# Finer software pipeline for the embedding and the two transformer layers: new tensor-engine, scalar-engine and vector-engine wave orders, embedding evacuation moved to the scalar engine

A Trainium2 kernel in raw Bass, reviewed for correctness before it was run.

## The reference

~~~python
import numpy as np
import jax
import jax.numpy as jnp
def _softmax(x, axis=-1):
    return jax.nn.softmax(x, axis=axis)
def _gelu(x):
    return jax.nn.gelu(x, approximate=True)
def _silu(x):
    return jax.nn.silu(x)
def _sigmoid(x):
    return jax.nn.sigmoid(x)
def _layernorm(x, axis=-1, eps=1e-05):
    m = jnp.mean(x, axis=axis, keepdims=True)
    v = jnp.var(x, axis=axis, keepdims=True)
    return (x - m) / jnp.sqrt(v + eps)
def _scatter_add(tgt, idx, src, axis=0):
    return tgt.at[idx].add(src)
def _segment_sum(src, seg, n):
    return jax.ops.segment_sum(src, seg, n)
kernel_name = 'mk_gnn_preln_d2_gnn_r32_00412c'
def setup_inputs(seed: int=0):
    np.random.seed(seed)
    _w = jnp.asarray
    def _rec_inputs():
        import jax
        import jax.numpy as jnp
        _gk = jax.random.key(seed)
        x = -0.000202 + 1 * jax.random.normal(jax.random.fold_in(_gk, 1), (3125, 128), jnp.float32)
        src = jax.random.randint(jax.random.fold_in(_gk, 2), (50000,), 0, 3125, jnp.int32)
        dst = jax.random.randint(jax.random.fold_in(_gk, 3), (50000,), 0, 3125, jnp.int32)
        _o = jnp.argsort(dst, stable=True)
        src = src[_o]
        dst = dst[_o]
        return (x, src, dst)
    x, src, dst = _rec_inputs()
    def _L0_gnn_setup():
        import jax, jax.numpy as jnp
        import numpy as np
        N_NODES = 50000
        N_EDGES = 25000
        D_IN, D_HID, D_OUT = (128, 256, 128)
        key = jax.random.key(seed)
        ks = jax.random.split(key, 12)
        inp = {'x': jax.random.normal(ks[0], (N_NODES, D_IN), dtype=jnp.float32), 'edge_src': jax.random.randint(ks[1], (N_EDGES,), 0, N_NODES, dtype=jnp.int32), 'edge_dst': jax.random.randint(ks[2], (N_EDGES,), 0, N_NODES, dtype=jnp.int32)}
        def lin(k, fi, fo):
            return jax.random.normal(k, (fi, fo), dtype=jnp.float32) * (1.0 / np.sqrt(fi))
        inp['Ws0'] = lin(ks[3], D_IN, D_HID)
        inp['Wn0'] = lin(ks[4], D_IN, D_HID)
        inp['b0'] = jnp.zeros((D_HID,), jnp.float32)
        inp['Ws1'] = lin(ks[5], D_HID, D_HID)
        inp['Wn1'] = lin(ks[6], D_HID, D_HID)
        inp['b1'] = jnp.zeros((D_HID,), jnp.float32)
        inp['Ws2'] = lin(ks[7], D_HID, D_OUT)
        inp['Wn2'] = lin(ks[8], D_HID, D_OUT)
        inp['b2'] = jnp.zeros((D_OUT,), jnp.float32)
        return inp
    _L0_gnn_all = _L0_gnn_setup()
    _L0_gnn_in = {k: v for k, v in _L0_gnn_all.items() if k in ('Ws0', 'Wn0', 'b0', 'Ws1', 'Wn1', 'b1', 'Ws2', 'Wn2', 'b2')}
    del _L0_gnn_all
    def _L1_gnn_setup():
        import jax, jax.numpy as jnp
        import numpy as np
        N = 50000
        E = 25000
        D = 128
        H = 8
        DH = D // H
        L = 2
        LN_EPS = 1e-05
        def layer_norm(x, w, b):
            m = jnp.mean(x, axis=-1, keepdims=True)
            v = jnp.mean((x - m) ** 2, axis=-1, keepdims=True)
            return (x - m) * jax.lax.rsqrt(v + LN_EPS) * w + b
        key = jax.random.key(seed)
        ks = jax.random.split(key, 16)
        s = 0.05
        def nrm(k, shape):
            return jax.random.normal(k, shape, jnp.float32) * s
        inp = {'h': jax.random.normal(ks[0], (N, D), jnp.float32), 'src': jax.random.randint(ks[1], (E,), 0, N), 'dst': jax.random.randint(ks[2], (E,), 0, N), 'W_emb': nrm(ks[3], (D, D)), 'Wq': nrm(ks[4], (L, D, D)), 'bq': jnp.zeros((L, D), jnp.float32), 'Wk': nrm(ks[5], (L, D, D)), 'bk': jnp.zeros((L, D), jnp.float32), 'Wv': nrm(ks[6], (L, D, D)), 'bv': jnp.zeros((L, D), jnp.float32), 'Wo': nrm(ks[7], (L, D, D)), 'bo': jnp.zeros((L, D), jnp.float32), 'ln1_w': jnp.ones((L, D), jnp.float32), 'ln1_b': jnp.zeros((L, D), jnp.float32), 'Wf1': nrm(ks[8], (L, D, 2 * D)), 'bf1': jnp.zeros((L, 2 * D), jnp.float32), 'Wf2': nrm(ks[9], (L, 2 * D, D)), 'bf2': jnp.zeros((L, D), jnp.float32), 'ln2_w': jnp.ones((L, D), jnp.float32), 'ln2_b': jnp.zeros((L, D), jnp.float32)}
        return inp
    _L1_gnn_all = _L1_gnn_setup()
    _L1_gnn_in = {k: v for k, v in _L1_gnn_all.items() if k in ('W_emb', 'Wq', 'bq', 'Wk', 'bk', 'Wv', 'bv', 'Wo', 'bo', 'ln1_w', 'ln1_b', 'Wf1', 'bf1', 'Wf2', 'bf2', 'ln2_w', 'ln2_b')}
    del _L1_gnn_all
    return {'x': x, 'src': src, 'dst': dst, 'L0_gnn_Ws0': _L0_gnn_in['Ws0'], 'L0_gnn_Wn0': _L0_gnn_in['Wn0'], 'L0_gnn_b0': _L0_gnn_in['b0'], 'L0_gnn_Ws1': _L0_gnn_in['Ws1'], 'L0_gnn_Wn1': _L0_gnn_in['Wn1'], 'L0_gnn_b1': _L0_gnn_in['b1'], 'L0_gnn_Ws2': _L0_gnn_in['Ws2'], 'L0_gnn_Wn2': _L0_gnn_in['Wn2'], 'L0_gnn_b2': _L0_gnn_in['b2'], 'L1_gnn_W_emb': _L1_gnn_in['W_emb'], 'L1_gnn_Wq': _L1_gnn_in['Wq'], 'L1_gnn_bq': _L1_gnn_in['bq'], 'L1_gnn_Wk': _L1_gnn_in['Wk'], 'L1_gnn_bk': _L1_gnn_in['bk'], 'L1_gnn_Wv': _L1_gnn_in['Wv'], 'L1_gnn_bv': _L1_gnn_in['bv'], 'L1_gnn_Wo': _L1_gnn_in['Wo'], 'L1_gnn_bo': _L1_gnn_in['bo'], 'L1_gnn_ln1_w': _L1_gnn_in['ln1_w'], 'L1_gnn_ln1_b': _L1_gnn_in['ln1_b'], 'L1_gnn_Wf1': _L1_gnn_in['Wf1'], 'L1_gnn_bf1': _L1_gnn_in['bf1'], 'L1_gnn_Wf2': _L1_gnn_in['Wf2'], 'L1_gnn_bf2': _L1_gnn_in['bf2'], 'L1_gnn_ln2_w': _L1_gnn_in['ln2_w'], 'L1_gnn_ln2_b': _L1_gnn_in['ln2_b']}
def reference(x, src, dst, L0_gnn_Ws0, L0_gnn_Wn0, L0_gnn_b0, L0_gnn_Ws1, L0_gnn_Wn1, L0_gnn_b1, L0_gnn_Ws2, L0_gnn_Wn2, L0_gnn_b2, L1_gnn_W_emb, L1_gnn_Wq, L1_gnn_bq, L1_gnn_Wk, L1_gnn_bk, L1_gnn_Wv, L1_gnn_bv, L1_gnn_Wo, L1_gnn_bo, L1_gnn_ln1_w, L1_gnn_ln1_b, L1_gnn_Wf1, L1_gnn_bf1, L1_gnn_Wf2, L1_gnn_bf2, L1_gnn_ln2_w, L1_gnn_ln2_b):
    import jax
    import jax.numpy as jnp
    def _L0_gnn_ref(x, edge_src, edge_dst, Ws0, Wn0, b0, Ws1, Wn1, b1, Ws2, Wn2, b2):
        import jax, jax.numpy as jnp
        import numpy as np
        N_NODES = 50000
        N_EDGES = 25000
        D_IN, D_HID, D_OUT = (128, 256, 128)
        n = x.shape[0]
        deg = jax.ops.segment_sum(jnp.ones(edge_dst.shape, x.dtype), edge_dst, num_segments=n)
        inv_deg = jnp.where(deg > 0, 1.0 / jnp.maximum(deg, 1.0), 0.0)[:, None]
        def sage_conv(h, Ws, Wn, b):
            agg = jax.ops.segment_sum(h[edge_src], edge_dst, num_segments=n)
            h_neigh = agg * inv_deg
            return h @ Ws + h_neigh @ Wn + b
        h = jax.nn.relu(sage_conv(x, Ws0, Wn0, b0))
        h = jax.nn.relu(sage_conv(h, Ws1, Wn1, b1))
        h = jax.nn.relu(sage_conv(h, Ws2, Wn2, b2))
        return h
    def _L1_gnn_ref(h, src, dst, W_emb, Wq, bq, Wk, bk, Wv, bv, Wo, bo, ln1_w, ln1_b, Wf1, bf1, Wf2, bf2, ln2_w, ln2_b):
        import jax, jax.numpy as jnp
        import numpy as np
        N = 50000
        E = 25000
        D = 128
        H = 8
        DH = D // H
        L = 2
        LN_EPS = 1e-05
        def layer_norm(x, w, b):
            m = jnp.mean(x, axis=-1, keepdims=True)
            v = jnp.mean((x - m) ** 2, axis=-1, keepdims=True)
            return (x - m) * jax.lax.rsqrt(v + LN_EPS) * w + b
        n = h.shape[0]
        scale = 1.0 / np.sqrt(DH)
        h = h @ W_emb
        for l in range(L):
            q = (h @ Wq[l] + bq[l]).reshape(n, H, DH)
            k = (h @ Wk[l] + bk[l]).reshape(n, H, DH)
            v = (h @ Wv[l] + bv[l]).reshape(n, H, DH)
            s = jnp.einsum('ehd,ehd->eh', k[src], q[dst]) * scale
            s = jnp.exp(jnp.clip(s, -5.0, 5.0))
            wV = jax.ops.segment_sum(v[src] * s[:, :, None], dst, num_segments=n)
            z = jax.ops.segment_sum(s, dst, num_segments=n)
            attn = (wV / (z[:, :, None] + 1e-06)).reshape(n, D)
            hx = layer_norm(h + attn @ Wo[l] + bo[l], ln1_w[l], ln1_b[l])
            ffn = jax.nn.relu(hx @ Wf1[l] + bf1[l]) @ Wf2[l] + bf2[l]
            h = layer_norm(hx + ffn, ln2_w[l], ln2_b[l])
        return h
    h = jnp.maximum(_layernorm(x, axis=-1), 0.0)
    x = x + _L0_gnn_ref(h, src, dst, L0_gnn_Ws0, L0_gnn_Wn0, L0_gnn_b0, L0_gnn_Ws1, L0_gnn_Wn1, L0_gnn_b1, L0_gnn_Ws2, L0_gnn_Wn2, L0_gnn_b2)
    h = jnp.maximum(_layernorm(x, axis=-1), 0.0)
    x = x + _L1_gnn_ref(h, src, dst, L1_gnn_W_emb, L1_gnn_Wq, L1_gnn_bq, L1_gnn_Wk, L1_gnn_bk, L1_gnn_Wv, L1_gnn_bv, L1_gnn_Wo, L1_gnn_bo, L1_gnn_ln1_w, L1_gnn_ln1_b, L1_gnn_Wf1, L1_gnn_bf1, L1_gnn_Wf2, L1_gnn_bf2, L1_gnn_ln2_w, L1_gnn_ln2_b)
    return x
_drawn_inputs = setup_inputs
def setup_inputs(seed=0):
    import zlib
    import numpy as np
    out = dict(_drawn_inputs(seed))
    spreads = {'L0_gnn_b0': (0.0, 0.1),
     'L0_gnn_b1': (0.0, 0.1),
     'L0_gnn_b2': (0.0, 0.1),
     'L1_gnn_bq': (0.0, 0.8),
     'L1_gnn_bk': (0.0, 0.8),
     'L1_gnn_bv': (0.0, 0.1),
     'L1_gnn_bo': (0.0, 0.1),
     'L1_gnn_ln1_w': (1.0, 0.2),
     'L1_gnn_ln1_b': (0.0, 0.1),
     'L1_gnn_bf1': (0.0, 0.1),
     'L1_gnn_bf2': (0.0, 0.1),
     'L1_gnn_ln2_w': (1.0, 0.2),
     'L1_gnn_ln2_b': (0.0, 0.1)}
    factors = {'L1_gnn_Wq': 5.936, 'L1_gnn_Wk': 5.595}
    for name, (base, spread) in spreads.items():
        noise = np.random.default_rng([zlib.crc32(name.encode()), seed]).standard_normal(out[name].shape)
        drawn = base * np.exp(spread * noise) if base else spread * noise
        out[name] = jnp.asarray(drawn.astype(out[name].dtype))
    for name, factor in factors.items():
        out[name] = (out[name] * factor).astype(out[name].dtype)
    return out
~~~

## The kernel before

This version passed the check below.

Parts that the change does not touch are left out, as marked.

~~~python
import concourse.bass as bass
import numpy as np
from concourse import mybir
from contextlib import ExitStack
def gnn_kernel(nc, x, src, dst, Ws0, Wn0, b0, Ws1, Wn1, b1, Ws2, Wn2, b2, W_emb, Wq, bq, Wk, bk, Wv, bv,
               Wo, bo, ln1_w, ln1_b, Wf1, bf1, Wf2, bf2, ln2_w, ln2_b, out):
    fp32 = mybir.dt.float32
    i32 = mybir.dt.int32
    ALU = mybir.AluOpType
    ACT = mybir.ActivationFunctionType
    AX = mybir.AxisListType.X
    DVE, PE, POOL, SP = (mybir.EngineType.DVE, mybir.EngineType.PE, mybir.EngineType.Pool, mybir.EngineType.SP)
    ds = bass.ds
    NODES, D = x.shape
    EDGES = src.shape[0]
    HID = Ws0.shape[1]
    LAYERS = Wq.shape[0]
    HEADS = 8
    DH = D // HEADS
    P = 128
    NT = 125
    TILES = NODES // NT
    GROUP = 4
    GR = [(t, min(t + GROUP, TILES)) for t in range(0, TILES, GROUP)]
    NG = len(GR)
    ETILES = -(-EDGES // P)
    CH = -(-ETILES // P)
    BLOCK = 8
    DEEP = 4
    RING = DEEP * BLOCK
    AHEAD = DEEP - 1
    STEPS = -(-(ETILES + TILES - 1) // RING) * RING
    ITERS = STEPS // RING
    BLOCKS = STEPS // BLOCK
    SAGE = 3
    WMAX = HID + 1
    MW = D + HEADS
    PAD_DST = NODES
    NCOLS = NODES + 1
    CHECK = EDGES // NT
    BANKS = -(-NCOLS // 512)
    EPS = 1e-5
    Z_EPS = 1e-6
    SPLIT = NT // 16 * 16
    rows_w = nc.dram_tensor("rows_w", [NODES, HID], fp32, kind="Internal").ap()
    rows_n = nc.dram_tensor("rows_n", [NODES, D], fp32, kind="Internal").ap()
    rows_w_t = rows_w.rearrange("(t p) w -> p t w", p=NT)
    rows_n_t = rows_n.rearrange("(t p) w -> p t w", p=NT)
    sorted_dst = nc.dram_tensor("sorted_dst", [ETILES * P, 1], i32, kind="Internal").ap()
    sorted_src = nc.dram_tensor("sorted_src", [ETILES * P, 1], i32, kind="Internal").ap()
    x_t = x.rearrange("(t p) w -> p t w", p=NT)
    out_t = out.rearrange("(t p) w -> p t w", p=NT)
    with ExitStack() as ctx:
        def sb(name, shape, dt=fp32):
            return ctx.enter_context(nc.sbuf_tensor(name, shape, dt))
        def sem(name):
            return ctx.enter_context(nc.semaphore(name))
# ... lines 58 to 66 left out
        S = sb("S", [NT, TILES, HID])
# ... lines 68 to 141 left out
        iota_int = prod[:, :, :].rearrange("p j n -> p (j n)")[:, 0:STEPS].bitcast(i32)
        ps = ctx.enter_context(nc.psum_tensor("ps", [P, 8, 512], fp32))
        flat = ps[:, :, :].rearrange("p b n -> p (b n)")
        def is_unsorted(engine):
            return nc.values_load_multi_w_load_instructions(
                unsorted[0:1, 0:1], engines=(engine,), min_val=0, max_val=EDGES,
                skip_runtime_bounds_check_because="a count of edges")[1][0] > 0
        def psT(n, tiles):
            return ps[:, n % 2, 0:tiles * NT].rearrange("p (j n) -> p j n", j=tiles)
        def psM(n, w, tiles):
            o = 1024 + 1024 * (n % 3)
            return flat[0:NT, o:o + tiles * w].rearrange("p (j n) -> p j n", j=tiles)
        psOT = flat[0:NT, 0:BLOCK * P].rearrange("p (j n) -> p j n", j=BLOCK)
        psQ = flat[:, 1024:1024 + BLOCK * D].rearrange("p (j n) -> p j n", j=BLOCK)
        def psA(j):
            return ps[0:NT, 4 + j // 2, (j % 2) * MW:(j % 2 + 1) * MW]
        def node_tiles(engine, first_step):
            return nc.values_load_multi_w_load_instructions(
                step_tile[0:1, ds(first_step, BLOCK)], engines=(engine,), min_val=0, max_val=TILES - 1,
                skip_runtime_bounds_check_because="step_tile is built in range")[1]
        def waves(*stages):
            return [(name, w - lag) for w in range(NG + max(lag for _, lag in stages))
                    for name, lag in stages if 0 <= w - lag < NG]
        LAYER_WAVES = []
        for l in range(LAYERS):
            st = [(f"o{l}", 0), (f"f{l}", 1)]
            if l + 1 < LAYERS:
                st.append((f"kv{l + 1}", 2))
            LAYER_WAVES.append(waves(*st))
        ENTRY_WAVES = waves(("emb", 0), ("kv0", 1))
        T_PARTS = {"n0": ["t0"], "n1": ["t1a", "t1b"], "n2": ["t2a", "t2b"], "emb": ["te"]}
        for l in range(LAYERS):
            T_PARTS[f"kv{l}"] = [f"th{l}"]
            T_PARTS[f"o{l}"] = [f"ta{l}"]
            T_PARTS[f"f{l}"] = [f"tx{l}", f"f1a{l}", f"f1b{l}"]
        M_ORDER, T_ORDER = [], []
        for s in range(SAGE):
            T_ORDER += [(t, g) for g in range(NG) for t in T_PARTS[f"n{s}"]]
            M_ORDER += [(f"n{s}", g) for g in range(NG)] + [(f"s{s}", g) for g in range(NG)]
        plan = [ENTRY_WAVES + [("q0", g) for g in range(NG)]]
        for l in range(LAYERS):
            plan.append(LAYER_WAVES[l] + ([(f"q{l + 1}", g) for g in range(NG)] if l + 1 < LAYERS else []))
        for part in plan:
            for name, g in part:
                T_ORDER += [(t, g) for t in T_PARTS.get(name, [])]
                M_ORDER.append((name, g))
        LN_ORDER = [("x", g) for g in range(NG)] + [("x2", g) for g in range(NG)]
        for l in range(LAYERS):
            LN_ORDER += waves((f"hx{l}", 0), (f"h{l}", 1))
        LN_UNIT = {u: n for n, u in enumerate(LN_ORDER)}
        M_UNIT = {u: n for n, u in enumerate(M_ORDER)}
        T_UNIT = {u: n for n, u in enumerate(T_ORDER)}
        ROW_STAGES = [("n0", HID), ("n1", HID), ("n2", D)] + [(f"kv{l}", 2 * D) for l in range(LAYERS)]
        def stored(s, g):
            per = len(range(g % 2, NG, 2))
            return (s * per + g // 2 + 1) * 32
        def row(v):
            return v.rearrange("(a n) -> a n", a=1).to_broadcast([NT, v.shape[0]])
        def column(v):
            return v.rearrange("(p a) -> p a", a=1)
        VECTORS = 16 * 15 * LAYERS
        BK, BV, BQ, BO, BF2, W_LN1, B_LN1, W_LN2, B_LN2 = range(9)
# ... lines 204 to 270 left out
        def _(sp):
            sp.dma_start(row_int[:, 0:CHECK], dst.rearrange("(p e) -> p e", e=CHECK)).then_inc(rows_loaded, 16)
            sp.wait_ge(edges_padded, 3)
            sp.dma_start(row_int[0:NT - 1, CHECK:CHECK + 1],
                         dst[CHECK:EDGES].rearrange("(p e) -> p e", e=CHECK)[:, 0:1],
                         allow_slow_non_contiguous=True).then_inc(rows_loaded, 16)
            def load_edges(arrays, loaded):
                full = EDGES // P
# ... lines 279 to 302 left out
            for name, w in ROW_STAGES:
                dram = rows_n_t if w == D else rows_w_t
                for g, (t0, t1) in enumerate(GR):
                    sp.wait_ge(m_evac, 3 + M_UNIT[(name, g)] + 1)
                    for lo, hi in ((0, SPLIT), (SPLIT, NT)):
                        sp.dma_start(dram[lo:hi, t0:t1, :],
# ... lines 309 to 315 left out
        def _(pool):
# ... lines 317 to 332 left out
            affines = [0]
            def affine(o, a, weight, bias, tiles):
                affines[0] += 1
                pool.tensor_tensor(o, a, weight.unsqueeze(1).to_broadcast([NT, tiles, D]), ALU.mult)\
# ... lines 337 to 339 left out
            def residual_feed_forward(l):
                for g, (t0, t1) in enumerate(GR):
                    pool.wait_ge(hx_ready, l * NG + g + 1)
                    affine(y[:, t0:t1, :], hx[:, t0:t1, :], brow[:, l, W_LN1, :], brow[:, l, BF2, :], t1 - t0)\
                        .then_inc(hx_biased, 1)
            for s, (name, w) in enumerate(ROW_STAGES):
# ... lines 346 to 349 left out
                elif s < SAGE:
                    pool.wait_ge(t_done, T_UNIT[(f"t{s}b", NG - 1)] + 1)
                elif s == SAGE:
                    pool.wait_ge(x_summed, 1)
                else:
                    pool.wait_ge(y_ready, NG * (2 + s - SAGE))
                pool.memset(acc_flat[:, :], 0.0).then_inc(acc_zeroed, 1)
                for b in range(2):
                    pool.wait_ge(rows_stored[b], stored(s, max(g for g in range(NG) if g % 2 == b)))
                rows = rows_n if w == D else rows_w
                with pool.Fori(0, ITERS) as it:
# ... lines 361 to 369 left out
                if s == SAGE - 1:
                    pool.wait_ge(vectors_loaded, VECTORS)
                    for l in range(LAYERS):
                        pool.tensor_tensor(brow[:, l, BF2, :], brow[:, l, BF2, :], brow[:, l, B_LN1, :], ALU.add)\
                            .then_inc(rows_added, 1)
                        if l > 0:
                            pool.tensor_tensor(brow[:, l, BO, :], brow[:, l, BO, :], brow[:, l - 1, B_LN2, :],
                                               ALU.add).then_inc(rows_added, 1)
                    pool.wait_ge(rows_added, 2 * LAYERS - 1)
                if s >= SAGE:
                    l = s - SAGE
# ... lines 381 to 393 left out
        def _(act):
            def load_layer(parts):
                for a, b in parts:
                    act.dma_start(a, b).then_inc(layer_w_loaded, 16)
            def attention_in(l):
                return ((Wqkv[:, 0, :], Wk[l]), (Wqkv[:, 1, :], Wv[l]), (Wqkv[:, 2, :], Wq[l]))
            def attention_out(l):
                return ((Wo_s[:, :], Wo[l]), (Wf1_s[:, :], Wf1[l]),
                        (Wf2_s[:, :, :], Wf2[l].rearrange("(k p) n -> p k n", p=P)))
            def evac_t(name, g):
                n = T_UNIT[(name, g)]
                t0, t1 = GR[g]
                act.wait_ge(t_done, n + 1)
                if name[:2] == "f1":
                    l, c = int(name[3:]), "ab".index(name[2])
                    if (l, g) > (0, 1):
                        act.wait_ge(m_done, M_UNIT[(f"f{l}", g - 2) if g >= 2 else (f"f{l - 1}", NG - 2 + (g + NG) % 2)] + 1)
                    act.activation(fT[:, c, g % 2, 0:t1 - t0, :], psT(n, t1 - t0), ACT.Relu,
                                   bias=bf1_col[:, l, c:c + 1]).then_inc(t_evac, 1)
                elif name[:2] == "tx" or name[:2] == "th" and name != "th0":
                    l, k = (int(name[2:]), 0) if name[:2] == "tx" else (int(name[2:]) - 1, 2)
                    act.activation(hT[:, 0, t0:t1, :], psT(n, t1 - t0), ACT.Identity, scale=ln_col[:, l, k:k + 1],
                                   bias=ln_col[:, l, k + 1:k + 2]).then_inc(t_evac, 1)
                else:
                    k = 1 if name[-1] == "b" else 0
                    func = ACT.Relu if name[:2] in ("t0", "t1", "t2", "te") else ACT.Copy
                    act.activation(hT[:, k, t0:t1, :], psT(n, t1 - t0), func).then_inc(t_evac, 1)
            def evac_part(stages):
                for t, g in T_ORDER:
                    if t in stages:
                        evac_t(t, g)
            def std(unit, g):
                t0, t1 = GR[g]
                act.wait_ge(var_ready, LN_UNIT[(unit, g)] + 1)
                act.activation(rstd[:, t0:t1], mean_var[:, t0:t1, 1], ACT.Sqrt, bias=eps_col[:, 0:1])\
                   .then_inc(std_ready, 1)
            act.wait_ge(eps_ready, 1)
            for w in range(NG + 1):
                if w < NG:
                    std("x", w)
                if w > 0:
                    evac_t("t0", w - 1)
            vectors = []
            for l in range(LAYERS):
                for k, v in enumerate((bk, bv, bq, bo, bf2, ln1_w, ln1_b, ln2_w, ln2_b)):
                    vectors.append((brow[:, l, k, :], row(v[l])))
# ... lines 440 to 444 left out
            for a, b in vectors:
                act.dma_start(a, b).then_inc(vectors_loaded, 16)
            load_layer(attention_in(0) + attention_out(0))
            def lay_indices(used, count, blk, first_step):
                act.wait_ge(used, count)
                act.sem_inc(act_step, 1)
                act.copy(idx_ring[:, blk % DEEP, :], step_src[:, ds(first_step, BLOCK)]).then_inc(idx_ready, 1)
            act.wait_ge(table_ready, 1)
            for blk in range(AHEAD):
                lay_indices(block_free, blk + 1, blk, blk * BLOCK)
            for s in range(SAGE):
                if s > 0:
                    evac_part((f"t{s}a", f"t{s}b"))
                with act.Fori(0, ITERS) as it:
                    for blk in range(DEEP):
                        lay_indices(block_free, s * BLOCKS + it * DEEP + blk + DEEP, blk + AHEAD,
                                    it * RING + (blk + AHEAD) * BLOCK)
            for w in range(NG + 1):
                if w < NG:
                    std("x2", w)
                    evac_t("te", w)
                if w > 0:
                    evac_t("th0", w - 1)
            for l in range(LAYERS):
                if l > 0:
                    act.wait_ge(m_done, M_UNIT[(f"f{l - 1}", NG - 1)] + 1)
                    load_layer(attention_out(l))
                if l + 1 < LAYERS:
                    act.wait_ge(m_done, M_UNIT[(f"q{l}", NG - 1)] + 1)
                    load_layer(attention_in(l + 1))
                act.wait_ge(oT_done, l * (BLOCKS + 1) + 1)
                act.activation(onehotT[:, :, :], psOT, ACT.Copy).then_inc(oT_evac, 1)
                with act.Fori(0, ITERS) as it:
                    for blk in range(DEEP):
                        n = l * BLOCKS + it * DEEP + blk
                        lay_indices(msg_ready, n + 1, blk + AHEAD, it * RING + (blk + AHEAD) * BLOCK)
                        act.wait_ge(clip_done, n + 1)
                        act.wait_ge(onehot_free, SAGE * BLOCKS + n - 1 + DEEP)
                        act.activation(msg[:, blk % 2, :, D:MW], clipped[:, :, :], ACT.Exp).then_inc(exp_done, 1)
                        act.wait_ge(oT_done, n + l + 2)
                        act.wait_ge(q_done, n + l + 1)
                        act.activation(onehotT[:, :, :], psOT, ACT.Copy).then_inc(oT_evac, 1)
                for w in range(NG + 2):
                    if w < NG:
                        evac_t(f"ta{l}", w)
                    if 0 <= w - 1 < NG:
                        std(f"hx{l}", w - 1)
                    if 0 <= w - 2 < NG:
                        std(f"h{l}", w - 2)
                    if 0 <= w - 1 < NG:
                        for t in (f"tx{l}", f"f1a{l}", f"f1b{l}"):
                            evac_t(t, w - 1)
                    if l + 1 < LAYERS and 0 <= w - 2 < NG:
                        evac_t(f"th{l + 1}", w - 2)
        @block.tensor
        def _(pe):
            pe.sem_inc(block_free, DEEP)
            pe.sem_inc(msg_ready, 1)
            pe.sem_inc(onehot_free, DEEP)
            pe.sem_inc(added, 2)
            pe.sem_inc(t_evac, 2)
            pe.sem_inc(m_evac, 3)
            def transposes(name, g, src_tile):
                n = T_UNIT[(name, g)]
                t0, t1 = GR[g]
                pe.wait_ge(t_evac, n + 1)
                for t in range(t0, t1):
                    last = pe.transpose(psT(n, t1 - t0)[:, t - t0, :], src_tile(t), ident[0:NT, 0:NT])
                last.then_inc(t_done, 1)
            def products(name, g, w, kk, operand, weight, reads=None):
                n = M_UNIT[(name, g)]
                t0, t1 = GR[g]
                pe.wait_ge(m_evac, n + 1)
                if reads:
                    pe.wait_ge(t_evac, 2 + T_UNIT[(reads, g)] + 1)
                for t in range(t0, t1):
                    for k in range(kk):
                        last = pe.matmul(psM(n, w, t1 - t0)[:, t - t0, :], operand(k, t), weight(k),
                                         start=k == 0, stop=k == kk - 1)
                last.then_inc(m_done, 1)
            def hT_tile(k, t):
                return hT[:, k, t, :]
            def sage_steps(s, w):
                with pe.Fori(0, ITERS) as it:
                    for blk in range(DEEP):
                        pe.wait_ge(onehot_ready, s * BLOCKS + it * DEEP + blk + 1)
                        for j in range(BLOCK):
# ... lines 532 to 535 left out
                            pe.matmul(ps[0:NT, j % 2, 0:w], onehot[:, blk, j, :], slots[:, b, 0:w],
                                      start=True, stop=True).then_inc(summed, 1)
                        pe.wait_ge(summed, s * STEPS + it * RING + (blk + 1) * BLOCK)
                        pe.sem_inc(block_free, 1)
# ... lines 540 to 550 left out
            with pe.If(is_unsorted(PE)):
# ... lines 552 to 558 left out
                with pe.Fori(0, ETILES) as t:
                    pe.wait_ge(match_ready, t + (ETILES + 2))
                    sum_matches()
                    pe.matmul(ps[:, 7, 0:P], ones[:, :], diag, start=True, stop=True).then_inc(match_summed, 1)
            table_1, table_2 = 3, 5
            pe.wait_ge(y_ready, 1)
            for g in range(NG):
                pe.wait_ge(y_ready, g + 1)
                transposes("t0", g, lambda t: y[:, t, :])
                if g == 0:
                    pe.wait_ge(w_loaded, 7 * 16)
                if g < table_1:
                    products("n0", g, HID, 1, hT_tile, lambda k: W0[:, 0, :], "t0")
            pe.wait_ge(t_evac, 2 + NG)
            for g in range(table_1, NG):
                if g == table_1:
# ... lines 575 to 578 left out
                if g == table_2:
                    pe.wait_ge(picks_ready, 1)
                    for n in range(2):
                        for c in range(CH):
                            last = pe.matmul(ps[:, n, 0:STEPS], edge_f[:, n * CH + c, :], hit[:, c, :],
                                             start=c == 0, stop=c == CH - 1)
                        last.then_inc(rows_picked, 1)
                products("n0", g, HID, 1, hT_tile, lambda k: W0[:, 0, :], "t0")
            for g in range(NG):
                products("s0", g, HID, 1, hT_tile, lambda k: W0[:, 1, :])
            pe.wait_ge(table_ready, 1)
            sage_steps(0, HID + 1)
            for s, W, w in ((1, W1, HID), (2, W2, D)):
                for g in range(NG + 1):
                    if g < NG:
                        pe.wait_ge(comb_ready, (s - 1) * NG + g + 1)
                        for k in range(2):
                            transposes(f"t{s}{'ab'[k]}", g, lambda t: acc[0:NT, t, k * P:(k + 1) * P])
                    if g > 0:
                        products(f"n{s}", g - 1, w, 2, hT_tile, lambda k: W[:, 0, k, :], f"t{s}b")
                for g in range(NG):
                    products(f"s{s}", g, w, 2, hT_tile, lambda k: W[:, 1, k, :])
                pe.wait_ge(t_evac, 2 + T_UNIT[(f"t{s}b", NG - 1)] + 1)
                sage_steps(s, w)
            def node_wave(name, g):
                stage, l = (name, 0) if name == "emb" else (name[:-1], int(name[-1]))
                if stage == "emb":
                    pe.wait_ge(y_ready, NG + g + 1)
                    transposes("te", g, lambda t: y[:, t, :])
                    products(name, g, D, 1, hT_tile, lambda k: We[:, :], "te")
                elif stage == "kv":
                    pe.wait_ge(h_ready, l * NG + g + 1)
                    if g == 0:
                        pe.wait_ge(layer_w_loaded, 16 * (6 if l == 0 else 6 * l + 3))
                    transposes(f"th{l}", g, lambda t: h[:, t, :])
                    products(name, g, 2 * D, 1, hT_tile,
                             lambda k: Wqkv[:, 0:2, :].rearrange("p a n -> p (a n)"), f"th{l}")
                elif stage == "q":
                    products(name, g, D, 1, hT_tile, lambda k: Wqkv[:, 2, :])
                elif stage == "o":
                    pe.wait_ge(y_ready, (2 + l) * NG + g + 1)
                    if g == 0:
                        pe.wait_ge(layer_w_loaded, 16 * (6 * (l + 1) + (3 if l + 1 < LAYERS else 0)))
                    transposes(f"ta{l}", g, lambda t: y[:, t, :])
                    products(name, g, D, 1, hT_tile, lambda k: Wo_s[:, :], f"ta{l}")
                elif stage == "f":
                    pe.wait_ge(hx_ready, l * NG + g + 1)
                    transposes(f"tx{l}", g, lambda t: hx[:, t, :])
                    t0, t1 = GR[g]
                    for c in range(2):
                        n = T_UNIT[(f"f1{'ab'[c]}{l}", g)]
                        pe.wait_ge(t_evac, max(n + 1, 2 + T_UNIT[(f"tx{l}", g)] + 1))
                        last = pe.matmul(ps[:, n % 2, 0:(t1 - t0) * NT], Wf1_s[:, c * P:(c + 1) * P],
                                         hT[:, 0, t0:t1, :].rearrange("p t n -> p (t n)"), start=True, stop=True)
                        last.then_inc(t_done, 1)
                    products(name, g, D, 2, lambda k, t: fT[:, k, g % 2, t - t0, :], lambda k: Wf2_s[:, k, :],
                             f"f1b{l}")
            for name, g in plan[0]:
                node_wave(name, g)
            for l in range(LAYERS):
                pe.wait_ge(m_evac, 3 + M_UNIT[(f"q{l}", NG - 1)] + 1)
                def transpose_onehots(blk):
                    for j in range(BLOCK):
                        last = pe.transpose(psOT[:, j, :], onehot[:, blk, j, :], ident[:, :])
                    last.then_inc(oT_done, 1)
                def pick_queries(tiles):
                    for j in range(BLOCK):
                        last = pe.matmul(psQ[:, j, :], onehotT[:, j, :],
                                         q[:, ds(tiles[j], 1), :].rearrange("p a n -> p (a n)"),
                                         start=True, stop=True)
                    last.then_inc(q_done, 1)
                pe.wait_ge(onehot_ready, (SAGE + l) * BLOCKS + 1)
# ... lines 651 to 653 left out
                with pe.Fori(0, ITERS) as it:
                    for blk in range(DEEP):
                        n = l * BLOCKS + it * DEEP + blk
                        tiles = node_tiles(PE, it * RING + (blk + 1) * BLOCK)
                        pe.wait_ge(onehot_ready, SAGE * BLOCKS + n + 2)
                        transpose_onehots((blk + 1) % DEEP)
                        pe.wait_ge(oT_evac, n + l + 2)
                        pe.wait_ge(prod_done, n + 1)
                        pick_queries(tiles)
                        pe.wait_ge(msg_ready, n + 2)
                        for j in range(BLOCK):
                            if j % 2 == 0:
                                pe.wait_ge(added, 2 + SAGE * STEPS + n * BLOCK + j + 2 - BLOCK)
                            pe.matmul(psA(j), onehot[:, blk, j, :], msg[:, blk % 2, j, :],
                                      start=True, stop=True).then_inc(summed, 1)
                        pe.wait_ge(summed, SAGE * STEPS + n * BLOCK + BLOCK)
                        pe.sem_inc(onehot_free, 1)
                pe.wait_ge(oT_evac, (l + 1) * (BLOCKS + 1))
                for name, g in plan[1 + l]:
                    node_wave(name, g)
        @block.vector
        def _(dve):
            chain = [0]
            def link(ins):
                chain[0] += 1
                ins.then_inc(dve_order, 1)
                dve.wait_ge(dve_order, chain[0])
            def bc(ap, shape):
                return ap.to_broadcast(shape)
            def norm_stats(g, src_tile):
                tiles = range(*GR[g])
                for t in tiles:
                    last = dve.bn_stats(stats[:, t, :], src_tile(t))
                link(last)
                for t in tiles:
                    last = dve.bn_aggr(mean_var[:, t, :], stats[:, t, :])
                last.then_inc(var_ready, 1)
            def norm_apply(unit, g, src_tile, dest_tile, weight=None, addend=None):
                tiles = range(*GR[g])
                t0, t1 = GR[g]
                dve.wait_ge(std_ready, LN_UNIT[(unit, g)] + 1)
# ... lines 695 to 707 left out
                return last
            def evac(name, g, dest, w, addend=None, row_stage=None):
                n = M_UNIT[(name, g)]
                t0, t1 = GR[g]
# ... lines 712 to 716 left out
                if addend is None:
                    dve.tensor_copy(dest, psM(n, w, t1 - t0)).then_inc(m_evac, 1)
                else:
                    dve.tensor_tensor(dest, psM(n, w, t1 - t0), addend, ALU.add).then_inc(m_evac, 1)
            def row_of(ap, g, w):
                t0, t1 = GR[g]
                return bc(ap.unsqueeze(1), [NT, t1 - t0, w])
            def build_onehots(blk, first_step):
                return dve.tensor_tensor(
                    onehot[:, blk, :, :],
                    bc(iota_f[:, 0:NT].unsqueeze(1), [P, BLOCK, NT]),
                    bc(step_dst[:, ds(first_step, BLOCK)].unsqueeze(2), [P, BLOCK, NT]), ALU.is_equal)
            def add_block(tiles, bank, w, count, waited=1, sums=1):
                for j in range(BLOCK):
                    if sums == 1:
# ... lines 732 to 811 left out
            dve.wait_ge(falls_summed, 1)
            dve.tensor_copy(unsorted[:, :], ps[0:1, 0, 0:1]).then_inc(order_known, 1)
            dve.wait_ge(order_known, 1)
            with dve.If(is_unsorted(DVE)):
                sort_edges()
            dve.wait_ge(x_loaded, 32)
            for g in range(NG + 1):
                if g < NG:
                    norm_stats(g, lambda t: xs[:, t, :])
                if g > 0:
                    norm_apply("x", g - 1, lambda t: xs[:, t, :], lambda t: y[:, t, :]).then_inc(y_ready, 1)
            dve.wait_ge(edges_loaded, 6 * 16)
            for n in range(2):
# ... lines 825 to 864 left out
            dve.tensor_scalar(deg_pos[:, :], deg, 0.0, None, ALU.is_gt)
            link(dve.tensor_scalar(inv_deg[:, :], deg, 1.0, None, ALU.max))
            link(dve.reciprocal(inv_deg[:, :], inv_deg[:, :]))
            link(dve.tensor_tensor(inv_deg[:, :], inv_deg[:, :], deg_pos[:, :], ALU.mult))
            for s, w, bias in ((1, HID, bias_s[:, 1, :]), (2, D, bias_n[:, :])):
                for g in range(NG):
                    combine(g, HID).then_inc(comb_ready, 1)
                for g in range(NG):
                    evac(f"n{s}", g, None, w, None, s)
                for g, (t0, t1) in enumerate(GR):
                    evac(f"s{s}", g, S[:, t0:t1, 0:w], w, row_of(bias, g, w))
                dve.wait_ge(m_evac, 3 + M_UNIT[(f"s{s}", NG - 1)] + 1)
                sage_steps(s, w)
            def node_out(name, g):
                t0, t1 = GR[g]
                n = M_UNIT[(name, g)]
                stage, l = (name, 0) if name == "emb" else (name[:-1], int(name[-1]))
                if stage == "emb":
                    evac(name, g, h[:, t0:t1, :], D)
                    dve.wait_ge(m_evac, 3 + n + 1)
                    dve.sem_inc(h_ready, 1)
                elif stage == "kv":
                    evac(name, g, None, 2 * D,
                         row_of(brow[:, l, BK:BV + 1, :].rearrange("p a n -> p (a n)"), g, 2 * D), SAGE + l)
                elif stage == "q":
                    evac(name, g, q[:, t0:t1, :], D, row_of(brow[:, l, BQ, :], g, D))
                elif stage == "o":
                    dve.wait_ge(h_biased, l * NG + g + 1)
                    evac(name, g, hx[:, t0:t1, :], D, h[:, t0:t1, :])
                    dve.wait_ge(m_evac, 3 + n + 1)
                    norm_stats(g, lambda t: hx[:, t, :])
                elif stage == "f":
                    dve.wait_ge(hx_biased, l * NG + g + 1)
                    evac(name, g, h[:, t0:t1, :], D, y[:, t0:t1, :])
                    dve.wait_ge(m_evac, 3 + n + 1)
                    norm_stats(g, lambda t: h[:, t, :])
            def hx_out(l, g):
                norm_apply(f"hx{l}", g, lambda t: hx[:, t, :], lambda t: hx[:, t, :]).then_inc(hx_ready, 1)
            def h_out(l, g):
                if l + 1 < LAYERS:
                    norm_apply(f"h{l}", g, lambda t: h[:, t, :], lambda t: h[:, t, :]).then_inc(h_ready, 1)
                else:
                    dve.wait_ge(x_biased, 1)
                    norm_apply(f"h{l}", g, lambda t: h[:, t, :], lambda t: y[:, t, :],
                               brow[:, l, W_LN2, :], lambda t: xs[:, t, :]).then_inc(out_ready, 1)
            dve.wait_ge(vectors_loaded, VECTORS)
            for w in range(NG + 2):
                if w < NG:
                    t0, t1 = GR[w]
                    link(combine(w, D))
                    link(dve.scalar_tensor_tensor(xs[:, t0:t1, :], acc[0:NT, t0:t1, 0:D], 0.0, xs[:, t0:t1, :],
                                                  ALU.max, ALU.add))
                    norm_stats(w, lambda t: xs[:, t, :])
                if 0 < w <= NG:
                    node_out("emb", w - 1)
                if w < NG:
                    norm_apply("x2", w, lambda t: xs[:, t, :], lambda t: y[:, t, :]).then_inc(y_ready, 1)
                if w == NG:
                    dve.sem_inc(x_summed, 1)
                if w > 1:
                    node_out("kv0", w - 2)
            for g in range(NG):
                node_out("q0", g)
            dve.sem_inc(prod_done, 1)
            for l in range(LAYERS):
                first = (SAGE + l) * STEPS
                dve.wait_ge(m_evac, 3 + M_UNIT[(f"q{l}", NG - 1)] + 1)
                dve.wait_ge(acc_zeroed, SAGE + l + 1)
                def attention_block(m, it_plus, blk, first_step, add_before):
# ... lines 934 to 960 left out
                with dve.Fori(0, ITERS - 1) as it:
                    for k in range(1, DEEP + 1):
                        attention_block(m0 + it * DEEP + k, it + (1 if k < DEEP else 2), k % DEEP,
                                        it * RING + k * BLOCK, True)
                for k in range(1, DEEP):
                    attention_block(m0 + BLOCKS - DEEP + k, ITERS, k, STEPS - RING + k * BLOCK, True)
                add_block(node_tiles(DVE, STEPS - BLOCK), psA, MW, first + STEPS - BLOCK, 2, 2)
                dve.wait_ge(added, 2 + first + STEPS)
                def normalise(g):
                    t0, t1 = GR[g]
                    link(dve.tensor_tensor(acc2[0:NT, t0:t1, 0, :], acc2[0:NT, t0:t1, 0, :], acc2[0:NT, t0:t1, 1, :],
                                           ALU.add))
                    link(dve.tensor_scalar(zr[:, t0:t1, :], acc2[0:NT, t0:t1, 0, D:MW], Z_EPS, None, ALU.add))
                    link(dve.reciprocal(zr[:, t0:t1, :], zr[:, t0:t1, :]))
                    dve.tensor_tensor(
                        y[:, t0:t1, :].rearrange("p t (h e) -> p t h e", h=HEADS),
                        acc2[0:NT, t0:t1, 0, 0:D].rearrange("p t (h e) -> p t h e", h=HEADS),
                        bc(zr[:, t0:t1, :].unsqueeze(3), [NT, t1 - t0, HEADS, DH]), ALU.mult).then_inc(y_ready, 1)
                for w in range(NG + 3):
                    if 0 <= w - 1 < NG:
                        node_out(f"o{l}", w - 1)
                    if w < NG:
                        normalise(w)
                    if 0 <= w - 1 < NG:
                        hx_out(l, w - 1)
                    if 0 <= w - 2 < NG:
                        node_out(f"f{l}", w - 2)
                    if l + 1 < LAYERS and 0 <= w - 3 < NG:
                        node_out(f"kv{l + 1}", w - 3)
                    if 0 <= w - 2 < NG:
                        h_out(l, w - 2)
                if l + 1 < LAYERS:
                    for g in range(NG):
                        node_out(f"q{l + 1}", g)
_INS = ['x', 'src', 'dst', 'L0_gnn_Ws0', 'L0_gnn_Wn0', 'L0_gnn_b0', 'L0_gnn_Ws1', 'L0_gnn_Wn1', 'L0_gnn_b1',
        'L0_gnn_Ws2', 'L0_gnn_Wn2', 'L0_gnn_b2', 'L1_gnn_W_emb', 'L1_gnn_Wq', 'L1_gnn_bq', 'L1_gnn_Wk', 'L1_gnn_bk',
        'L1_gnn_Wv', 'L1_gnn_bv', 'L1_gnn_Wo', 'L1_gnn_bo', 'L1_gnn_ln1_w', 'L1_gnn_ln1_b', 'L1_gnn_Wf1',
        'L1_gnn_bf1', 'L1_gnn_Wf2', 'L1_gnn_bf2', 'L1_gnn_ln2_w', 'L1_gnn_ln2_b']
_OUTS = [((3125, 128), 'float32')]
def kernel(**inputs):
# ... lines 1001 to 1006 left out
    for name in _INS:
        a = _np.ascontiguousarray(inputs[name])
        arrays[f"in_{name}_dram"] = a
        args.append(nc.dram_tensor(f"in_{name}_dram", a.shape, _mybir.dt.from_np(a.dtype), kind="ExternalInput").ap())
    for i, (shape, dtype) in enumerate(_OUTS):
        dt = _mybir.dt.from_np(_np.dtype(dtype))
        args.append(nc.dram_tensor(f"out_{i}_dram", shape, dt, kind="ExternalOutput").ap())
# ... lines 1014 to 1017 left out
~~~

## The change

The per-stage waves are split into single tensor-engine units (transposes, feed-forward halves, products), so each unit is issued when its input is about to be ready and a transpose no longer sits directly in front of the product that waits for it. One list, `PLAN`, now yields both `T_ORDER` and `M_ORDER`, and the scalar and vector engines follow the same order. The embedding product goes into the two transpose banks through `psE`, and the scalar engine copies it to `h`, which takes that work off the vector engine. In the layers the vector engine normalises attention one group ahead and runs the second layer norm two groups behind the first.

~~~diff
--- before.py
+++ after.py
@@ -147,8 +147,10 @@
                 unsorted[0:1, 0:1], engines=(engine,), min_val=0, max_val=EDGES,
                 skip_runtime_bounds_check_because="a count of edges")[1][0] > 0
         def psT(n, tiles):
             return ps[:, n % 2, 0:tiles * NT].rearrange("p (j n) -> p j n", j=tiles)
+        def psE(n, tiles):
+            return ps[0:NT, n % 2, 0:tiles * D].rearrange("p (j n) -> p j n", j=tiles)
         def psM(n, w, tiles):
             o = 1024 + 1024 * (n % 3)
             return flat[0:NT, o:o + tiles * w].rearrange("p (j n) -> p j n", j=tiles)
         psOT = flat[0:NT, 0:BLOCK * P].rearrange("p (j n) -> p j n", j=BLOCK)
@@ -161,34 +163,25 @@
                 skip_runtime_bounds_check_because="step_tile is built in range")[1]
         def waves(*stages):
             return [(name, w - lag) for w in range(NG + max(lag for _, lag in stages))
                     for name, lag in stages if 0 <= w - lag < NG]
-        LAYER_WAVES = []
+        PLAN = [waves(("te", 0), ("th0", 1), ("emb", 0), ("kv0", 1)) + [("q0", g) for g in range(NG)]]
         for l in range(LAYERS):
-            st = [(f"o{l}", 0), (f"f{l}", 1)]
-            if l + 1 < LAYERS:
-                st.append((f"kv{l + 1}", 2))
-            LAYER_WAVES.append(waves(*st))
-        ENTRY_WAVES = waves(("emb", 0), ("kv0", 1))
-        T_PARTS = {"n0": ["t0"], "n1": ["t1a", "t1b"], "n2": ["t2a", "t2b"], "emb": ["te"]}
-        for l in range(LAYERS):
-            T_PARTS[f"kv{l}"] = [f"th{l}"]
-            T_PARTS[f"o{l}"] = [f"ta{l}"]
-            T_PARTS[f"f{l}"] = [f"tx{l}", f"f1a{l}", f"f1b{l}"]
+            more = l + 1 < LAYERS
+            PLAN.append(waves(
+                (f"ta{l}", 0), (f"tx{l}", 1), (f"f{l}", 2), (f"o{l}", 0), (f"f1a{l}", 1),
+                *([(f"th{l + 1}", 3)] if more else []), (f"f1b{l}", 1), *([(f"kv{l + 1}", 3)] if more else []))
+                + ([(f"q{l + 1}", g) for g in range(NG)] if more else []))
+        T_NAMES = ("te", "th", "emb", "ta", "tx", "f1a", "f1b")
         M_ORDER, T_ORDER = [], []
         for s in range(SAGE):
-            T_ORDER += [(t, g) for g in range(NG) for t in T_PARTS[f"n{s}"]]
+            T_ORDER += [(t, g) for g in range(NG) for t in (("t0",) if s == 0 else (f"t{s}a", f"t{s}b"))]
             M_ORDER += [(f"n{s}", g) for g in range(NG)] + [(f"s{s}", g) for g in range(NG)]
-        plan = [ENTRY_WAVES + [("q0", g) for g in range(NG)]]
-        for l in range(LAYERS):
-            plan.append(LAYER_WAVES[l] + ([(f"q{l + 1}", g) for g in range(NG)] if l + 1 < LAYERS else []))
-        for part in plan:
-            for name, g in part:
-                T_ORDER += [(t, g) for t in T_PARTS.get(name, [])]
-                M_ORDER.append((name, g))
+        for name, g in sum(PLAN, []):
+            (T_ORDER if name.startswith(T_NAMES) else M_ORDER).append((name, g))
         LN_ORDER = [("x", g) for g in range(NG)] + [("x2", g) for g in range(NG)]
         for l in range(LAYERS):
-            LN_ORDER += waves((f"hx{l}", 0), (f"h{l}", 1))
+            LN_ORDER += waves((f"h{l}", 2), (f"hx{l}", 0))
         LN_UNIT = {u: n for n, u in enumerate(LN_ORDER)}
         M_UNIT = {u: n for n, u in enumerate(M_ORDER)}
         T_UNIT = {u: n for n, u in enumerate(T_ORDER)}
         ROW_STAGES = [("n0", HID), ("n1", HID), ("n2", D)] + [(f"kv{l}", 2 * D) for l in range(LAYERS)]
@@ -413,8 +406,10 @@
                 elif name[:2] == "tx" or name[:2] == "th" and name != "th0":
                     l, k = (int(name[2:]), 0) if name[:2] == "tx" else (int(name[2:]) - 1, 2)
                     act.activation(hT[:, 0, t0:t1, :], psT(n, t1 - t0), ACT.Identity, scale=ln_col[:, l, k:k + 1],
                                    bias=ln_col[:, l, k + 1:k + 2]).then_inc(t_evac, 1)
+                elif name == "emb":
+                    act.activation(h[:, t0:t1, :], psE(n, t1 - t0), ACT.Copy).then_inc(t_evac, 1)
                 else:
                     k = 1 if name[-1] == "b" else 0
                     func = ACT.Relu if name[:2] in ("t0", "t1", "t2", "te") else ACT.Copy
                     act.activation(hT[:, k, t0:t1, :], psT(n, t1 - t0), func).then_inc(t_evac, 1)
@@ -464,8 +459,10 @@
                     std("x2", w)
                     evac_t("te", w)
                 if w > 0:
                     evac_t("th0", w - 1)
+                if w < NG:
+                    evac_t("emb", w)
             for l in range(LAYERS):
                 if l > 0:
                     act.wait_ge(m_done, M_UNIT[(f"f{l - 1}", NG - 1)] + 1)
                     load_layer(attention_out(l))
@@ -483,20 +480,17 @@
                         act.activation(msg[:, blk % 2, :, D:MW], clipped[:, :, :], ACT.Exp).then_inc(exp_done, 1)
                         act.wait_ge(oT_done, n + l + 2)
                         act.wait_ge(q_done, n + l + 1)
                         act.activation(onehotT[:, :, :], psOT, ACT.Copy).then_inc(oT_evac, 1)
-                for w in range(NG + 2):
-                    if w < NG:
-                        evac_t(f"ta{l}", w)
-                    if 0 <= w - 1 < NG:
-                        std(f"hx{l}", w - 1)
-                    if 0 <= w - 2 < NG:
-                        std(f"h{l}", w - 2)
-                    if 0 <= w - 1 < NG:
-                        for t in (f"tx{l}", f"f1a{l}", f"f1b{l}"):
-                            evac_t(t, w - 1)
-                    if l + 1 < LAYERS and 0 <= w - 2 < NG:
-                        evac_t(f"th{l + 1}", w - 2)
+                for w in range(NG + 3):
+                    for name, g in ((f"ta{l}", w), (f"tx{l}", w - 1), (f"h{l}", w - 2), (f"f1a{l}", w - 1),
+                                    (f"hx{l}", w), (f"th{l + 1}", w - 3), (f"f1b{l}", w - 1)):
+                        if not 0 <= g < NG:
+                            continue
+                        if name[0] == "h":
+                            std(name, g)
+                        elif name != f"th{LAYERS}":
+                            evac_t(name, g)
         @block.tensor
         def _(pe):
             pe.sem_inc(block_free, DEEP)
             pe.sem_inc(msg_ready, 1)
@@ -599,43 +593,56 @@
                 for g in range(NG):
                     products(f"s{s}", g, w, 2, hT_tile, lambda k: W[:, 1, k, :])
                 pe.wait_ge(t_evac, 2 + T_UNIT[(f"t{s}b", NG - 1)] + 1)
                 sage_steps(s, w)
-            def node_wave(name, g):
-                stage, l = (name, 0) if name == "emb" else (name[:-1], int(name[-1]))
-                if stage == "emb":
+            def node_unit(name, g):
+                t0, t1 = GR[g]
+                stage, l = (name, 0) if name in ("te", "emb") else (name[:-1], int(name[-1]))
+                if stage == "te":
                     pe.wait_ge(y_ready, NG + g + 1)
                     transposes("te", g, lambda t: y[:, t, :])
-                    products(name, g, D, 1, hT_tile, lambda k: We[:, :], "te")
+                elif stage == "emb":
+                    n = T_UNIT[(name, g)]
+                    pe.wait_ge(t_evac, max(n + 1, 2 + T_UNIT[("te", g)] + 1))
+                    for t in range(t0, t1):
+                        last = pe.matmul(psE(n, t1 - t0)[:, t - t0, :], hT[:, 0, t, :], We[:, :],
+                                         start=True, stop=True)
+                    last.then_inc(t_done, 1)
+                elif stage == "th":
+                    if l == 0:
+                        pe.wait_ge(t_evac, 2 + T_UNIT[("emb", g)] + 1)
+                    else:
+                        pe.wait_ge(h_ready, (l - 1) * NG + g + 1)
+                    transposes(name, g, lambda t: h[:, t, :])
                 elif stage == "kv":
-                    pe.wait_ge(h_ready, l * NG + g + 1)
                     if g == 0:
                         pe.wait_ge(layer_w_loaded, 16 * (6 if l == 0 else 6 * l + 3))
-                    transposes(f"th{l}", g, lambda t: h[:, t, :])
                     products(name, g, 2 * D, 1, hT_tile,
                              lambda k: Wqkv[:, 0:2, :].rearrange("p a n -> p (a n)"), f"th{l}")
                 elif stage == "q":
                     products(name, g, D, 1, hT_tile, lambda k: Wqkv[:, 2, :])
+                elif stage == "ta":
+                    pe.wait_ge(y_ready, (2 + l) * NG + g + 1)
+                    transposes(name, g, lambda t: y[:, t, :])
                 elif stage == "o":
-                    pe.wait_ge(y_ready, (2 + l) * NG + g + 1)
                     if g == 0:
                         pe.wait_ge(layer_w_loaded, 16 * (6 * (l + 1) + (3 if l + 1 < LAYERS else 0)))
-                    transposes(f"ta{l}", g, lambda t: y[:, t, :])
                     products(name, g, D, 1, hT_tile, lambda k: Wo_s[:, :], f"ta{l}")
+                elif stage == "tx":
+                    pe.wait_ge(hx_ready, l * NG + g + 1)
+                    transposes(name, g, lambda t: hx[:, t, :])
+                elif stage in ("f1a", "f1b"):
+                    c = "ab".index(stage[2])
+                    n = T_UNIT[(name, g)]
+                    pe.wait_ge(t_evac, max(n + 1, 2 + T_UNIT[(f"tx{l}", g)] + 1))
+                    pe.matmul(ps[:, n % 2, 0:(t1 - t0) * NT], Wf1_s[:, c * P:(c + 1) * P],
+                              hT[:, 0, t0:t1, :].rearrange("p t n -> p (t n)"), start=True, stop=True)\
+                        .then_inc(t_done, 1)
                 elif stage == "f":
-                    pe.wait_ge(hx_ready, l * NG + g + 1)
-                    transposes(f"tx{l}", g, lambda t: hx[:, t, :])
-                    t0, t1 = GR[g]
-                    for c in range(2):
-                        n = T_UNIT[(f"f1{'ab'[c]}{l}", g)]
-                        pe.wait_ge(t_evac, max(n + 1, 2 + T_UNIT[(f"tx{l}", g)] + 1))
-                        last = pe.matmul(ps[:, n % 2, 0:(t1 - t0) * NT], Wf1_s[:, c * P:(c + 1) * P],
-                                         hT[:, 0, t0:t1, :].rearrange("p t n -> p (t n)"), start=True, stop=True)
-                        last.then_inc(t_done, 1)
                     products(name, g, D, 2, lambda k, t: fT[:, k, g % 2, t - t0, :], lambda k: Wf2_s[:, k, :],
                              f"f1b{l}")
-            for name, g in plan[0]:
-                node_wave(name, g)
+            for name, g in PLAN[0]:
+                node_unit(name, g)
             for l in range(LAYERS):
                 pe.wait_ge(m_evac, 3 + M_UNIT[(f"q{l}", NG - 1)] + 1)
                 def transpose_onehots(blk):
                     for j in range(BLOCK):
@@ -668,10 +675,10 @@
                                       start=True, stop=True).then_inc(summed, 1)
                         pe.wait_ge(summed, SAGE * STEPS + n * BLOCK + BLOCK)
                         pe.sem_inc(onehot_free, 1)
                 pe.wait_ge(oT_evac, (l + 1) * (BLOCKS + 1))
-                for name, g in plan[1 + l]:
-                    node_wave(name, g)
+                for name, g in PLAN[1 + l]:
+                    node_unit(name, g)
         @block.vector
         def _(dve):
             chain = [0]
             def link(ins):
@@ -877,14 +884,10 @@
                 sage_steps(s, w)
             def node_out(name, g):
                 t0, t1 = GR[g]
                 n = M_UNIT[(name, g)]
-                stage, l = (name, 0) if name == "emb" else (name[:-1], int(name[-1]))
-                if stage == "emb":
-                    evac(name, g, h[:, t0:t1, :], D)
-                    dve.wait_ge(m_evac, 3 + n + 1)
-                    dve.sem_inc(h_ready, 1)
-                elif stage == "kv":
+                stage, l = name[:-1], int(name[-1])
+                if stage == "kv":
                     evac(name, g, None, 2 * D,
                          row_of(brow[:, l, BK:BV + 1, :].rearrange("p a n -> p (a n)"), g, 2 * D), SAGE + l)
                 elif stage == "q":
                     evac(name, g, q[:, t0:t1, :], D, row_of(brow[:, l, BQ, :], g, D))
@@ -914,10 +917,8 @@
                     link(combine(w, D))
                     link(dve.scalar_tensor_tensor(xs[:, t0:t1, :], acc[0:NT, t0:t1, 0:D], 0.0, xs[:, t0:t1, :],
                                                   ALU.max, ALU.add))
                     norm_stats(w, lambda t: xs[:, t, :])
-                if 0 < w <= NG:
-                    node_out("emb", w - 1)
                 if w < NG:
                     norm_apply("x2", w, lambda t: xs[:, t, :], lambda t: y[:, t, :]).then_inc(y_ready, 1)
                 if w == NG:
                     dve.sem_inc(x_summed, 1)
@@ -975,21 +976,22 @@
                     dve.tensor_tensor(
                         y[:, t0:t1, :].rearrange("p t (h e) -> p t h e", h=HEADS),
                         acc2[0:NT, t0:t1, 0, 0:D].rearrange("p t (h e) -> p t h e", h=HEADS),
                         bc(zr[:, t0:t1, :].unsqueeze(3), [NT, t1 - t0, HEADS, DH]), ALU.mult).then_inc(y_ready, 1)
+                normalise(0)
                 for w in range(NG + 3):
-                    if 0 <= w - 1 < NG:
-                        node_out(f"o{l}", w - 1)
-                    if w < NG:
-                        normalise(w)
-                    if 0 <= w - 1 < NG:
-                        hx_out(l, w - 1)
+                    if w + 1 < NG:
+                        normalise(w + 1)
                     if 0 <= w - 2 < NG:
                         node_out(f"f{l}", w - 2)
+                    if w < NG:
+                        node_out(f"o{l}", w)
+                    if 0 <= w - 2 < NG:
+                        h_out(l, w - 2)
+                    if w < NG:
+                        hx_out(l, w)
                     if l + 1 < LAYERS and 0 <= w - 3 < NG:
                         node_out(f"kv{l + 1}", w - 3)
-                    if 0 <= w - 2 < NG:
-                        h_out(l, w - 2)
                 if l + 1 < LAYERS:
                     for g in range(NG):
                         node_out(f"q{l + 1}", g)
 _INS = ['x', 'src', 'dst', 'L0_gnn_Ws0', 'L0_gnn_Wn0', 'L0_gnn_b0', 'L0_gnn_Ws1', 'L0_gnn_Wn1', 'L0_gnn_b1',
~~~

## The check

The check is the build for the chip, then a run in the instruction-level simulator with its race detector on. The run must end, and the outputs must be finite and agree with the reference within bounds. The ways it can end:

A. it passes
B. a data race: two accesses to the same memory (SBUF, PSUM or DRAM) that nothing orders, a PSUM bank conflict among them
C. a semaphore race: a wait that different increments can meet, or an increment or clear that is not ordered with a wait and can change what the wait sees
D. deadlock or hang: instructions wait on each other for ever, whether the build finds the cycle, the simulator stops, or the run times out
E. NaN or inf turns up in an output or on the way
F. wrong values: finite, but they differ from the reference by more than the check allows
G. a read of memory that was never written or still holds another tile's data, or an access out of bounds
H. the build refuses the kernel: no space, an operand or instruction that the hardware rules do not allow, or a check of the builder such as low-precision accumulation
I. the chip stops the program with an error

## The review, before the run

Constants used: TILES=25, GROUP=4, NG=7 (the last group has one tile), LAYERS=2.

**Transpose ring (banks 0 and 1, `t_done`/`t_evac`).** Unit n may start once unit n-2 is evacuated, so the scalar engine must evacuate in exactly `T_ORDER`.
- Entry: `PLAN[0]` gives te w, th0 w-1, emb w. The scalar loop runs the same three in that order. SAGE takes units 0–34, so te0=35, emb0=36, te1=37, th0_0=38, emb1=39, and the last is th0_6=55.
- Layers: the plan gives ta w, tx w-1, f1a w-1, th w-3, f1b w-1. The new scalar tuple gives the same order with the two `std` calls between.
- For l=1 the name `th2` is skipped, and the spare wave w=9 is empty.
- Name parsing: `"f1"` (layer 1) does not start with `"f1a"` or `"f1b"`, so it stays in `M_ORDER`. `"emb"` ends in "b", but its own branch precedes the `k = 1` test.

**Product ring (banks 2–7, `m_done`/`m_evac`).** `M_ORDER` per wave is f w-2, o w, kv w-3, and the vector loop evacuates in that order. In steady state unit n-3 is the same stage one group earlier, already evacuated in the previous wave. The embedding leaves both `M_ORDER` and the `m_evac` increments, so SP's `3 + M_UNIT + 1` waits stay right.

**Layer norms.** `LN_ORDER` is h w-2, hx w. `norm_stats` runs in f w-2 and then o w, and `std` is called in the same order. `mean_var` and `rstd` are indexed by group, and h and hx of one group are two waves apart, joined by hx_ready → tx → f1 → f.

**`h`, now written by the scalar engine.**
- th0 waits `2 + T_UNIT[("emb", g)] + 1`.
- `h_ready` now counts only `h_out` of layer 0. The wait `(l - 1) * NG + g + 1` asks for 1..7 and gets 7.
- The Pool bias on `h` follows its `rows_stored` waits, which imply kv0 evacuated, th0 transposed and emb copied.
- The scalar write of group w follows `y_ready` of x2 w, hence after `combine(w)`. Sharing bytes with the same group of `S` would therefore also be ordered.

**`hT` reuse.** emb reads the te data. th0's overwrite needs emb's `t_done` and then its evacuation. tx g overwrites ta g only after o g → hx_ready. th g overwrites tx g only after f1b g → f g → h_ready. All are ordered.

**`fT` reuse.** The evacuation of f1a g waits for `m_done` of f g-2. Tensor-engine wave g issues f g-2, and f1a g comes in wave g+1. The layer-1 wrap picks f0 groups 6 and 5, which have the right parities.

**Deadlock.** In wave w the tensor engine issues f w-2 and o w before f1a w-1. `std h` and `std hx` therefore get their data without needing later units. f1b w-1 needs at most f1a w-1 evacuated, which is behind only `std h`. kv w-3 needs th w-3, behind `std hx w`, which needs o w, already issued. `h_out` on the last layer waits `x_biased`; the old loop also reached that wait before later `hx_ready` increments, so Pool must signal it before its residual loop. No cycle was found.

**Bank hand-over.** Attention's `psOT` takes banks 0 and 1. The last T unit before it is th0_6 or th1_6, and the following kv waits for its evacuation. On return, `oT_evac` and `y_ready` guard the banks.

**Shapes and numerics.** psE is [125, 4·128], exactly one bank. The product operands are unchanged, and scalar Copy in fp32 replaces a vector copy.

**Weights.** o 0 waits for the layer weights before f1a 0. W_emb is covered as before.

**Least trusted place.** Pool's left-out block, which biases `h`: a leftover `h_ready` wait using the old counts would hang. The `rows_stored` chain makes such a wait unnecessary, and the visible uses are all updated.

Chances: A 88%, B 4%, C 1%, D 4%, E 0.5%, F 1%, G 0.5%, H 0.5%, I 0.5%.

Forecast: A

## The result

The version passed the check.

## Why

The simulator run ended, the race detector was silent and the values agreed. The printed code gives a reason at each risky place that it shows. No earlier try and no run with a part left out is shown, so every slip below is reasoned and not run.

**Transpose ring.** `psT` and `psE` share banks 0 and 1 by unit number (`n % 2`), and `t_evac` is only a count. It is sound because the scalar engine evacuates in exactly the order of `T_ORDER`. On entry the units are te0=35, emb0=36, te1=37, th0 of group 0=38, emb1=39. The scalar loop has the same order, with `evac_t("emb", w)` after `evac_t("th0", w - 1)`.

Suppose the two were swapped. After units 0 to 37, `t_evac` is 40. Evacuating emb1 early would make it 41, which is what unit 40 (te2) waits for. kv0 of group 0, which stands before te2 and also waits for 41, could then read `hT` before th0 was copied into it, and te2 could overwrite bank 0 while th0 of group 0 still sat there unread.

**`h` between two engines.** The scalar engine now writes `h` and the tensor engine transposes it. The order comes from `pe.wait_ge(t_evac, 2 + T_UNIT[("emb", g)] + 1)`. For groups 0 to 5 this equals the ring wait: for group 0 both are 39. For group 6, emb is unit 54 and th0 is unit 55. The ring asks only for 56, while the explicit wait asks for 57. Without that line the last group could be transposed before its copy had finished.

**`h_ready`.** The embedding no longer raises it, so it counts only `h_out` of layer 0. The wait became `(l - 1) * NG + g + 1`, which asks layer 1 for 1 to 7. Keeping `l * NG` would have asked for 8 to 14, with only 7 increments in the visible code, and hung.

**`hT` and `fT`.** te of a group is overwritten by th0 only after the embedding product has been evacuated. tx overwrites ta only after o and `hx_ready`. th of layer 1 overwrites tx only after f and `h_ready`. The evacuation of f1a for group g waits for `m_done` of f for group g-2, issued one wave earlier. On entering layer 1 the wrap picks groups 6 and 5, which have the parities of groups 0 and 1.

**Product ring and layer norms.** `PLAN` issues f, o, kv in each wave, and the vector loop evacuates f, o, kv. `LN_ORDER` is h with lag 2, then hx with lag 0. This matches `norm_stats` on the vector engine and `std` on the scalar engine. Written out, `LN_ORDER` is the same list as before the change (hx0, hx1, h0, hx2, h1 and so on), so its new form renumbers nothing. If one of the three had a different order, a count could vouch for the wrong group.

**Deadlock.** In a wave the tensor engine issues f and o before f1a, and the scalar engine has `std` for h before f1a and for hx before f1b. So no `std` needs a tensor-engine unit whose evacuation comes after it on the scalar engine. In the last layer, when `h_out` of group 0 reaches `dve.wait_ge(x_biased, 1)`, two groups of that layer have raised `hx_ready`. The old loop had raised the same two at that point.

**Not settled.** The Pool lines that bias `h` and raise `x_biased` are left out, as is the allocation of `h`. The pass shows that they fit the new order, but not by which line.

## On a chip

No run on a chip is shown. The Trainium skill's PSUM page says that two engines on one bank and quadrant at once raise an error on trn2 and can return wrong data, so the `psE` hand-over between the tensor and scalar engines rests on the `t_done` and `t_evac` waits in the code. Whether the new order is faster is not shown either.

## The review in hindsight

The forecast was right. The deciding step was to number the units, "te0=35, emb0=36, te1=37, th0_0=38, emb1=39", and set them beside the scalar loop. For `M_ORDER` and `LN_ORDER` the order within a wave was compared, without numbers. The check of `h_ready` ("asks for 1..7 and gets 7") closed one hang in the visible code.

One sentence is too broad: "In steady state unit n-3 is the same stage one group earlier". That holds in layer 0, where a wave has three products. Layer 1 has only f and o, so three units before f of group w-2 is o of group w-2. That unit was evacuated two waves earlier, so the conclusion stands.

The review quoted the wait of th0 on emb but did not compare it with the ring wait. The comparison shows that the line adds something only for group 6, where a test of the early groups would miss its absence.

Naming the left-out Pool block as the least trusted place was fair. The 4% given to hangs as a whole was reasonable.

## What to carry to other kernels

When a pipeline is reordered and its semaphores are bare counts, number the units and compare the order on every engine that raises or waits on the count. One swapped pair can let a count vouch for the wrong buffer. When a producer moves to another engine, recount the semaphore it used to raise and correct every wait on it. Work out the last group separately, because a wait that is redundant in steady state can be the only ordering at the tail.
